# A change to a kernel

A Trainium2 kernel in raw Bass for eight cores. Each change is traced through the code before it is run; then its result is given, and at the end why.

## The inputs

The reference program's inputs, by name, type and shape, before any split over the cores:

~~~text
x: float32 [64, 64, 256]
ctx_2048: float32 [64, 64, 256]
L0_xattn_ln_w: float32 [256]
L0_xattn_ln_b: float32 [256]
L0_xattn_wq: float32 [2048, 256]
L0_xattn_wq_scale: float32 []
L0_xattn_q_in_scale: float32 [256]
L0_xattn_wqx: float32 [2048, 256]
L0_xattn_wqx_scale: float32 []
L0_xattn_qx_in_scale: float32 [256]
L0_xattn_wk: float32 [1024, 256]
L0_xattn_wk_scale: float32 []
L0_xattn_k_in_scale: float32 [256]
L0_xattn_wv: float32 [1024, 256]
L0_xattn_wv_scale: float32 []
L0_xattn_v_in_scale: float32 [256]
L0_xattn_w_kv_x: float32 [2048, 256]
L0_xattn_qln_w: float32 [128]
L0_xattn_qln_b: float32 [128]
L0_xattn_kln_w: float32 [128]
L0_xattn_kln_b: float32 [128]
L0_xattn_qxln_w: float32 [128]
L0_xattn_qxln_b: float32 [128]
L0_xattn_kxln_w: float32 [128]
L0_xattn_kxln_b: float32 [128]
L0_xattn_wproj: float32 [256, 4096]
L0_xattn_proj_w_scale: float32 []
L0_xattn_proj_in_scale: float32 []
L0_xattn_proj_smooth: float32 [4096]
L0_ffn_gate_w: float32 [8, 256]
L0_ffn_w1: float32 [8, 256, 176]
L0_ffn_w3: float32 [8, 256, 176]
L0_ffn_w2: float32 [8, 176, 256]
L0_ffn_sw1: float32 [256, 352]
L0_ffn_sw3: float32 [256, 352]
L0_ffn_sw2: float32 [352, 256]
~~~

## The kernel

This version passes the check below. Parts that the changes do not touch are left out, as marked.

~~~python
from contextlib import ExitStack
import concourse.bass as bass
from concourse import mybir
F32 = mybir.dt.float32
F16 = mybir.dt.float16
BF16 = mybir.dt.bfloat16
U16 = mybir.dt.uint16
ALU = mybir.AluOpType
ACT = mybir.ActivationFunctionType
AX = mybir.AxisListType
P = 128
H = 256
KC = H // P
NH, G = 16, 8
E, I, SI = 8, 176, 352
NE = E + SI // I
FI = NE * I
NU = -(-FI // 256)
NB = -(-FI // 512)
BLK = 512
# ... lines 21 to 23 left out
EPS = 1e-5
# ... lines 25 to 28 left out
V_IN, V_LNW, V_LNB = 0, 8, 10
V_QLN, V_KLN, V_QXLN, V_KXLN = 12, 14, 16, 18
# ... lines 31 to 38 stand in the diff
           (3, "end"): (6,)}
UP_AT_DRAIN = {(0, "mid"): (0,), (0, "late"): (1,), (1, "fill"): (2,), (1, "mid"): (3,), (1, "late"): (4,), (2, "early"): (5,), (2, "late"): (6,)}
# ... lines 41 to 45 left out
GATE_AT_LAST = {(0, "early"): (0,), (0, "mid"): (1, 2), (0, "late"): (3,), (1, "early"): (4,), (1, "mid"): (5,), (1, "late"): (6,)}
DOWN_AT_LAST = {(1, "early"): (0, 1), (1, "mid"): (2,), (1, "late"): (3,), (2, "late"): (4,), (3, "end"): (5, 6)}
# ... lines 48 to 62 stand in the diff
        w_gate = sb("w_gate", [P, KC, E])
        vec = sb("vec", [P, NV])
        ident = sb("ident", [P, P])
        ident16 = sb("ident16", [P, P], BF16)
        expert_rows = sb("expert_rows", [P, 2 * NU * P], BF16)
        tri = sb("tri", [P, E, E])
        minus_half = sb("minus_half", [P, 12])
        inv_in = sb("inv_in", [P, 8])
        inv_smooth = sb("inv_smooth", [P, 32])
# ... lines 72 to 78 stand in the diff
        sigma = sb("sigma", [P, 4])
        isig = sb("isig", [P, 4])
        eps_ty = sb("eps_ty", [P, 4])
        xin = sb("xin", [P, H])
        cin = sb("cin", [P, H])
        xres = sb("xres", [P, H])
# ... lines 85 to 91 stand in the diff
        xs = sb("xs", [P, 4, KC, P], BF16)
        xm = sb("xm", [P, 4, KC, P], BF16)
        xq = sb("xq", [P, 4, KC, P], BF16)
        xp = sb("xp", [P, 4, 2, KC, P], F16)
# ... lines 96 to 103 left out
        vals = sb("vals", [P, 4, BLK])
# ... lines 105 to 125 left out
        g_gt = sb("g_gt", [P, E, E])
        g_eq = sb("g_eq", [P, E, E])
        g_rank = sb("g_rank", [P, E])
        g_sel = sb("g_sel", [P, E])
        comb = sb("comb", [P, E])
        rest = sb("rest", [P, E])
# ... lines 132 to 136 left out
        act_ff = sb("act_ff", [P, DEPTH, 2, P])
        yout = sb("yout", [P, H])
# ... lines 139 to 149 stand in the diff
        apart = sem("apart")
        x_in, c_in, r_in, out_sent = sem("x_in"), sem("cond_in"), sem("res_in"), sem("out_sent")
        z_transposed, c_transposed = sem("z_transposed"), sem("cond_transposed")
        proj_done, qk_transposed, scores_done = sem("proj_done"), sem("qk_transposed"), sem("scores_done")
        p_transposed, pv_done, o_done = sem("p_transposed"), sem("pv_done"), sem("o_done")
        xn_transposed, gate_done, comb_transposed = sem("xn_transposed"), sem("gate_done"), sem("comb_transposed")
        spread_done, up_done, down_done = sem("spread_done"), sem("up_done"), sem("down_done")
        zT_ready, condT_ready, raw_ready, v_ready = sem("zT_ready"), sem("condT_ready"), sem("raw_ready"), sem("v_ready")
        qkT_ready, exp_done, pT_ready, cat_scaled = sem("qkT_ready"), sem("exp_done"), sem("pT_ready"), sem("cat_scaled")
        xnT_ready, gexp_done, combT_ready = sem("xnT_ready"), sem("gate_exp_done"), sem("combT_ready")
        combs_ready, tanh_done = sem("combs_ready"), sem("tanh_done")
        first_in = sem("first_in")
        ln1_step, xqkv_step, xx_step = sem("ln1_step"), sem("xqkv_step"), sem("xx_step")
        stats_done, soft_step, quant_step = sem("stats_done"), sem("soft_step"), sem("quant_step")
        xhat_ready, xhat_act, xhat_pool = sem("xhat_ready"), sem("xhat_act"), sem("xhat_pool")
        o_added, ln2_step, gate_step = sem("o_added"), sem("ln2_step"), sem("gate_step")
        gated, out_ready, comb3_ready = sem("gated"), sem("out_ready"), sem("comb3_ready")
        ln1_pow, ln2_pow, rstd_step, p_ready = sem("ln1_pow"), sem("ln2_pow"), sem("rstd_step"), sem("p_ready")
        x1_kept, act_ready = sem("x1_kept"), sem("act_ready")
        def by(per, t, k):
            return max(0, min(per * t + k, per * TILES))
        def has(t, j=0):
            return 0 <= 4 * t + j < QUADS
# ... lines 173 to 178 left out
        def ups(f, j, place):
            if not ffn(f):
                return ()
            return (UP_AT_LAST if last_tile(f) else UP_AT_DRAIN if in_drain(f) else UP_AT).get((j, place), ())
        def gates(f, j, place):
            if not ffn(f):
                return ()
            return (GATE_AT_LAST if last_tile(f) else GATE_AT_DRAIN if in_drain(f) else UP_AT).get((j, place), ())
        def tanhs(f, j, place):
            if not ffn(f):
                return ()
            return (TANH_AT_LAST if last_tile(f) else TANH_AT_DRAIN if in_drain(f) else UP_AT).get((j, place), ())
        def earlier(u):
            return u + DEPTH * ((NU - 1 - u) // DEPTH)
        def downs(f, j, place):
            if not ffn(f):
                return ()
            return (DOWN_AT_LAST if last_tile(f) else DOWN_AT_DRAIN if in_drain(f) else DOWN_AT).get((j, place), ())
# ... lines 197 to 200 left out
        def up_bank(f, u):
            banks = (V_BANK, P_BANK[1], P_BANK[0], H_BANK) if last_tile(f) else (H_BANK, *P_BANK) if in_drain(f) else (H_BANK,)
            return bank[banks[u % len(banks)]]
# ... lines 204 to 209 left out
        def spread_to(f, q, a, b):
            where = (T_BANK[0], S_BANK, T_BANK[1], T_BANK[0]) if last_tile(f) else (T_BANK[0], Y_BANK, T_BANK[0], T_BANK[0])
            return bank[where[q]][:, P * a:P * b]
        block = es.enter_context(nc.Block())
# ... lines 214 to 229 stand in the diff
                sp.dma_start(cin[:, :], cond[bass.ts(t, P), :]).then_inc(c_in, 16)
            def residual(t):
                sp.wait_ge(o_added, by(4, t - 1, 4))
                sp.dma_start(xres[:, :], x[bass.ts(t, P), :]).then_inc(r_in, 16)
            def tile_loads(t):
# ... lines 235 to 238 left out
                if t < TILES:
                    residual(t)
# ... lines 241 to 249 stand in the diff
            for w, src in enumerate((w1T, w3T)):
# ... lines 251 to 257 stand in the diff
                tile_loads(t)
            sp.wait_ge(out_sent, 16 * TILES)
        @block.gpsimd
        def _(pool):
            done = [0]
            def made(instruction):
# ... lines 264 to 289 stand in the diff
                                        pattern=[[1, 2 * NU * P]], channel_multiplier=-I))
                made(pool.affine_select(out=rows, in_=rows, compare_op=ALU.is_ge, fill=0.0, base=I - 1,
                                        pattern=[[-1, 2 * NU * P]], channel_multiplier=I))
# ... lines 293 to 303 stand in the diff
                    load_proj(0)
                    load_proj(1)
                if (t, j) == (0, 2):
                    load_proj(2)
                    load_proj(3)
                if (t, j) == (0, 3):
# ... lines 310 to 320 stand in the diff
                    pool.wait_ge(p_ready, by(4, t, j))
                    made(pool.affine_select(out=tri[:, :, :], in_=tri[:, :, :], compare_op=ALU.is_ge, fill=0.0, base=-1,
# ... lines 323 to 330 stand in the diff
                def weigh(place):
                    f = t - 2
                    for u in gates(f, j, place):
# ... lines 334 to 339 left out
                        pool.tensor_tensor(act_ff[:, u % DEPTH, :, :], gu[:, u % DEPTH, :, :], combs[:, 2 * u:2 * u + 2, :],
                                           ALU.mult).then_inc(act_ready, 1)
                if ffn(t - 1) and j == 3:
                    pool.wait_ge(ln2_step, by(3, t - 1, 2))
                    pool.sem_inc(apart, 1)
# ... lines 345 to 347 left out
                if has(t, j):
# ... lines 349 to 355 left out
                    pool.tensor_tensor(st_a[:, :], stats[:, b, :, 2], stats[:, b, :, 5], ALU.add).then_inc(rstd_step, 1)
                    pool.tensor_tensor(st_b[:, :], me, mo, ALU.subtract).then_inc(rstd_step, 1)
                    pool.tensor_tensor(minus_mean[:, b, :], me, mo, ALU.add).then_inc(rstd_step, 1)
                    pool.wait_ge(rstd_step, by(44, t, k + 1))
                    pool.tensor_tensor(st_a[:, :], st_a[:, :], eps_head[:, j, :], ALU.add).then_inc(rstd_step, 1)
                    pool.wait_ge(rstd_step, by(44, t, k + 2))
                    pool.tensor_tensor(st_b[:, :], st_b[:, :], st_b[:, :], ALU.mult).then_inc(rstd_step, 1)
# ... lines 363 to 366 left out
                    pool.tensor_scalar(st_b[:, :], st_b[:, :], P / 4.0, 0.0, ALU.mult, ALU.add).then_inc(rstd_step, 1)
                    pool.wait_ge(rstd_step, by(44, t, k + 7))
                    pool.tensor_tensor(st_a[:, :], st_a[:, :], st_b[:, :], ALU.add).then_inc(rstd_step, 1)
# ... lines 370 to 373 left out
                    pool.tensor_tensor(shift[:, b, 4:12], minus_mean[:, b, 4:12], rstd[:, b, 4:12], ALU.mult).then_inc(rstd_step, 1)
                    pool.wait_ge(rstd_step, by(44, t, k + 11))
                    for h in range(8, 12):
                        last = pool.tensor_scalar(raw[:, b, h, :], raw[:, b, h, :], rstd[:, b, h:h + 1], shift[:, b, h:h + 1],
                                                  ALU.mult, ALU.add)
                    last.then_inc(xhat_pool, 1)
                t1, j1 = back(t, j, 1)
                if has(t1, j1):
# ... lines 382 to 385 left out
                    pool.tensor_tensor(probs[:, :, :].rearrange("p g (b t) -> p (g b) t", b=2), ex[:, :, :],
                                       rinv[:, :].unsqueeze(2).broadcast_to([P, 8, 64]), ALU.mult).then_inc(p_ready, 1)
                if j == 0:
                    weigh("early")
# ... lines 390 to 402 stand in the diff
                    pool.sem_inc(apart, 1)
                    pool.tensor_copy(x1keep[:, :], x1[:, :]).then_inc(x1_kept, 1)
                setup_later(t, j)
            run(pool, step)
        @block.scalar
# ... lines 408 to 414 stand in the diff
                t2, j2 = back(t, j, 2)
                cross1 = j1 >= 2
                def evac_T(blk):
                    ln = (V_KXLN if cross1 else V_KLN) if blk == 0 else (V_QXLN if cross1 else V_QLN)
                    act.wait_ge(qk_transposed, by(12, t1, 3 * j1 + blk + 1))
                    if blk == 0:
                        act.wait_ge(scores_done, by(4, t2, j2 + 1))
                    tb = T_BANK[blk % 2]
                    act.activation(qkT[:, 4 * blk:4 * blk + 4, :].rearrange("p a b -> p (a b)"), bank[tb][:, :],
                                   ACT.Identity, scale=ln_scale[:, (ln - V_QLN) // 2:(ln - V_QLN) // 2 + 1],
                                   bias=vec[:, ln + 1:ln + 2]).then_inc(qkT_ready, 1)
                def evac_raw(blk):
                    act.wait_ge(proj_done, by(16, t, 4 * j + blk + 1))
                    act.wait_ge(qk_transposed, by(12, t2, 3 * j2 + blk + 1))
                    act.activation(raw[:, b, 4 * blk:4 * blk + 4, :].rearrange("p a b -> p (a b)"),
                                   bank[P_BANK[blk % 2]][:, :], ACT.Copy).then_inc(raw_ready, 1)
                def evac_values():
# ... lines 432 to 436 left out
                    act.activation(vals[:, j, :], bank[P_BANK[1]][:, :], ACT.Copy, scale=sc).then_inc(v_ready, 1)
# ... lines 438 to 507 left out
                if ffn(t - 2) and j == 0:
                    act.wait_ge(comb_transposed, by(1, t - 2, 1))
                    act.wait_ge(spread_done, by(NB, t - 3, NB))
                    act.activation(combT[:, :], bank[T_BANK[1]][:, 0:64].bitcast(BF16), ACT.Copy).then_inc(combT_ready, 1)
                if has(t1, j1):
                    act.wait_ge(soft_step, by(16, t1, 4 * j1 + 2))
                    act.wait_ge(p_ready, by(4, t2, j2 + 1))
# ... lines 515 to 545 left out
        def _(dve):
            dve.memset(w_up[:, :, :, FI:256 * NU], 0.0).then_inc(pad_zeroed, 1)
# ... lines 548 to 573 stand in the diff
                                           eps_ty[:, ty:ty + 1].unsqueeze(2).broadcast_to([P, 2, h1 - h0]))
                last.then_inc(tab_step, 1)
            def norm_stats(s, per, t, k, src, stat, mv):
                dve.bn_stats(stat[:, :], src[:, :]).then_inc(s, 1)
                dve.wait_ge(s, by(per, t, k + 1))
                dve.sem_inc(apart, 1)
                dve.bn_aggr(mv[:, :], stat[:, :]).then_inc(s, 1)
# ... lines 581 to 600 left out
            def quantise(s, t, src, mask, dst, per, k, wait_dst):
                def clip():
                    dve.tensor_scalar(src, src, FP8_MAX, -FP8_MAX, ALU.min, ALU.max).then_inc(s, 1)
                def binade():
                    dve.wait_ge(s, by(per, t, k + 1))
                    dve.tensor_scalar(mask.bitcast(U16), src.bitcast(U16), 0x7F80, None, ALU.bitwise_and).then_inc(s, 1)
                def magic():
                    dve.wait_ge(s, by(per, t, k + 2))
                    dve.tensor_scalar(mask, mask, FP8_MIN_NORMAL, ROUND3, ALU.max, ALU.mult).then_inc(s, 1)
                def push():
                    dve.wait_ge(s, by(per, t, k + 3))
                    dve.tensor_tensor(src, src, mask, ALU.add).then_inc(s, 1)
                def pull():
                    dve.wait_ge(s, by(per, t, k + 4))
                    wait_dst()
                    dve.tensor_tensor(dst, src, mask, ALU.subtract).then_inc(s, 1)
                return clip, binade, magic, push, pull
            def step(t, j):
# ... lines 619 to 632 left out
                def head_stats(blk):
                    if not has(t, j):
                        return
                    dve.wait_ge(raw_ready, by(12, t, 3 * j + blk + 1))
# ... lines 637 to 663 left out
                def gate_unit(place):
                    fu = t - 2
                    for u in gates(fu, j, place):
# ... lines 667 to 672 left out
                        dve.scalar_tensor_tensor(gated_u, th[:, u % DEPTH, :, :].rearrange(flat), 1.0, up_bank(fu, u)[:, 0:256],
                                                 ALU.add, ALU.mult).then_inc(gated, 1)
# ... lines 675 to 681 left out
                def first_inputs():
                    for i, ty in enumerate((TK, TQ, TV)):
                        scaled_input(ty).then_inc(first_in, 1)
# ... lines 685 to 691 left out
                    dve.sem_inc(xqkv_step, 8)
                if has(t) and has(t + 1) and j == 2:
                    whole = "p a b c -> p (a b c)"
# ... lines 695 to 713 left out
                def rank_before():
                    if due:
                        dve.wait_ge(const_step, 18)
                        dve.wait_ge(gate_step, by(17, t - 2, 7))
                        dve.tensor_tensor(g_eq[:, :, :], g_eq[:, :, :], tri[:, :, :], ALU.mult).then_inc(gate_step, 1)
                def rank_ahead():
                    if due:
                        dve.wait_ge(gate_step, by(17, t - 2, 8))
                        dve.tensor_tensor(g_gt[:, :, :], g_gt[:, :, :], g_eq[:, :, :], ALU.add).then_inc(gate_step, 1)
                def rank_sum():
                    if due:
                        dve.wait_ge(gate_step, by(17, t - 2, 9))
                        dve.tensor_reduce(g_rank[:, :], g_gt[:, :, :], AX.X, ALU.add).then_inc(gate_step, 1)
                def select():
                    if due:
                        dve.wait_ge(gate_step, by(17, t - 2, 10))
                        dve.scalar_tensor_tensor(g_sel[:, :], g_rank[:, :], 1.5, g_sc[:, :], ALU.is_lt,
                                                 ALU.mult).then_inc(gate_step, 1)
                def select_sum():
                    if due:
                        dve.wait_ge(gate_step, by(17, t - 2, 11))
                        dve.tensor_reduce(g_col[:, 3:4], g_sel[:, :], AX.X, ALU.add).then_inc(gate_step, 1)
# ... lines 736 to 739 left out
                def weights():
                    if due:
                        dve.wait_ge(gate_step, by(17, t - 2, 13))
                        dve.tensor_scalar(comb[:, :], g_sel[:, :], g_col[:, 4:5], 0.5, ALU.mult, ALU.mult).then_inc(gate_step, 1)
                def weights_high():
                    if due:
                        dve.wait_ge(gate_step, by(17, t - 2, 14))
                        dve.wait_ge(comb_transposed, by(1, t - 3, 1))
                        dve.tensor_copy(comb3[:, 0, 0:E], comb[:, :]).then_inc(gate_step, 1)
                def weights_rest():
                    if due:
                        dve.wait_ge(gate_step, by(17, t - 2, 15))
                        dve.tensor_tensor(rest[:, :], comb[:, :], comb3[:, 0, 0:E], ALU.subtract).then_inc(gate_step, 1)
                def weights_middle():
                    if due:
                        dve.wait_ge(gate_step, by(17, t - 2, 16))
                        dve.tensor_copy(comb3[:, 1, 0:E], rest[:, :]).then_inc(gate_step, 1)
                def weights_low():
                    if due:
                        dve.wait_ge(gate_step, by(17, t - 2, 17))
                        dve.tensor_tensor(comb3[:, 2, 0:E], rest[:, :], comb3[:, 1, 0:E], ALU.subtract).then_inc(comb3_ready, 1)
# ... lines 761 to 767 left out
                if routing:
                    dve.wait_ge(ln2_pow, by(2, f, 2))
                    dve.wait_ge(xn_transposed, by(1, f - 1, 1))
                    dve.tensor_scalar(xn[:, :], x1[:, :], f_mv[:, 0:1], f_r[:, :], ALU.subtract, ALU.mult).then_inc(ln2_step, 1)
# ... lines 772 to 781 left out
                head_stats(2)
                select_sum()
# ... lines 784 to 802 stand in the diff
                if j == 0:
                    push()
# ... lines 805 to 807 left out
                if has(t1, j1):
                    dve.wait_ge(scores_done, by(4, t1, j1 + 1))
                    dve.tensor_reduce(smax[:, :], sc, AX.X, ALU.max).then_inc(soft_step, 1)
                weights_middle()
                if has(t1, j1):
                    dve.wait_ge(soft_step, by(16, t1, 4 * j1 + 1))
                    dve.wait_ge(exp_done, by(4, t2, j2 + 1))
                    dve.tensor_tensor(shifted[:, :, :], sc, smax[:, :].unsqueeze(2).broadcast_to([P, 8, 64]),
                                      ALU.subtract).then_inc(soft_step, 1)
                weights_low()
# ... lines 818 to 826 stand in the diff
                    normalise()
                if has(t) and j == 0:
                    dve.wait_ge(zT_ready, by(1, t, 1))
                    scaled_input(TX).then_inc(xx_step, 1)
                if has(t + 1) and j == 2:
# ... lines 832 to 834 left out
                    else:
                        for ty in (TQ, TK, TV):
                            last = scaled_input(ty)
                        last.then_inc(xqkv_step, 1)
                if routing:
                    dve.wait_ge(gate_done, by(1, f, 1))
                    dve.tensor_reduce(g_col[:, 0:1], lg, AX.X, ALU.max).then_inc(gate_step, 1)
                if has(t1, j1):
                    dve.wait_ge(exp_done, by(4, t1, j1 + 1))
                    dve.wait_ge(p_ready, by(4, t2, j2 + 1))
                    dve.tensor_reduce(rsum[:, :], ex[:, :, :], AX.X, ALU.add).then_inc(soft_step, 1)
                if routing:
                    dve.wait_ge(gate_step, by(17, f, 1))
                    dve.tensor_scalar(g_sh[:, :], lg, g_col[:, 0:1], None, ALU.subtract).then_inc(gate_step, 1)
# ... lines 849 to 865 left out
                if routing:
                    dve.wait_ge(gexp_done, by(1, f, 1))
                    dve.tensor_reduce(g_col[:, 1:2], g_ex[:, :], AX.X, ALU.add).then_inc(gate_step, 1)
                if routing:
# ... lines 870 to 872 left out
                    dve.tensor_scalar(g_sc[:, :], g_ex[:, :], g_col[:, 2:3], None, ALU.mult).then_inc(gate_step, 1)
# ... lines 874 to 878 left out
                if has(t3, j3):
# ... lines 880 to 886 left out
                    dst = x1 if j3 == 3 else xres
                    dve.scalar_tensor_tensor(dst[:, :], bank[S_BANK][:, 0:H], out_scale[:, :], xres[:, :],
                                             ALU.mult, ALU.add).then_inc(o_added, 1)
# ... lines 890 to 892 left out
                if ffn(f) and j == 2:
                    dve.wait_ge(o_added, by(4, f, 4))
                    dve.wait_ge(ln2_pow, by(2, f - 1, 1))
                    norm_stats(ln2_step, 3, f, 0, x1, f_stat, f_mv)
            run(dve, step)
        @block.tensor
        def _(pe):
            pe.wait_ge(const_step, 3)
            def transposes(dst, src, n):
# ... lines 902 to 907 stand in the diff
                t2, j2 = back(t, j, 2)
                t3, j3 = back(t, j, 3)
                cross = j >= 2
                def transpose_qk(blk):
                    pe.wait_ge((xhat_ready, xhat_act, xhat_pool)[blk], by(4, t1, j1 + 1))
                    if blk == 0:
# ... lines 914 to 930 left out
                    tb = bank[T_BANK[blk % 2]]
                    by_head = tb[:, :].rearrange("p (g b h s) -> p g h b s", g=2, b=2, h=2)
                    for i in range(4):
                        dst = tb[:, i * P:i * P + P] if blk == 0 else by_head[:, i // 2, i % 2]
                        last = nc.tensor.transpose(dst, raw[:, 1 - b, 4 * blk + i, :], ident[:, :])
                    last.then_inc(qk_transposed, 1)
                def project(blk):
                    if blk == 0:
                        pe.wait_ge(raw_ready, by(12, t1, 3 * j1 + 3))
                        if j == 0 and t == 0:
                            pe.wait_ge(first_in, 8)
                        elif j == 0:
# ... lines 943 to 959 stand in the diff
                    if (t, j, blk) == (0, 0, 3):
# ... lines 961 to 977 stand in the diff
                    if half == 0:
                        pe.wait_ge(pT_ready, by(4, t2, j2 + 1))
# ... lines 980 to 989 left out
                def up(u):
# ... lines 991 to 999 left out
                    elif in_drain(fu) and u == 1:
                        pe.wait_ge(raw_ready, by(12, TILES - 1, 12))
                    elif in_drain(fu) and u == 2:
# ... lines 1003 to 1005 left out
                    for w in range(2):
                        for ch in range(2):
                            dst = up_bank(fu, u)[:, 256 * w + P * ch:256 * w + P * ch + P]
                            at = 256 * u + P * ch
# ... lines 1010 to 1013 left out
                def down(fu, u):
# ... lines 1015 to 1051 left out
                if (t, j) == (2, 1):
                    pe.wait_ge(s_wd, 32)
# ... lines 1054 to 1077 left out
                if has(t2, j2):
                    pe.wait_ge(p_ready, by(4, t2, j2 + 1))
                    pe.wait_ge(qkT_ready, by(12, t1, 3 * j1 + 2))
                    transposes(T_BANK[1], lambda i: probs[:, i, :], 4).then_inc(p_transposed, 1)
                if has(t1, j1):
# ... lines 1083 to 1085 left out
                    for g in range(4):
                        for bt in range(2):
                            last = nc.tensor.matmul(bank[S_BANK][:, P * g + 64 * bt:P * g + 64 * bt + 64],
                                                    qkT[:, 4 + 2 * g + bt, :],
# ... lines 1090 to 1096 stand in the diff
                    project(3)
                if has(t) and j == 0:
# ... lines 1099 to 1104 left out
                if ffn(t - 1) and j == 3:
# ... lines 1106 to 1108 left out
                    for c in range(KC):
# ... lines 1110 to 1124 left out
                if has(t3, j3):
                    pe.wait_ge(quant_step, by(20, t3, 5 * j3 + 5))
                    if t3 == 0:
                        pe.wait_ge(s_wp[j3], 16)
# ... lines 1129 to 1145 left out
def kernel(**a):
# ... lines 1147 to 1149 left out
    pre = "L0_xattn_"
    ff = "L0_ffn_"
    a = {k: np.asarray(v) for k, v in a.items()}
    def turned(w):
        return np.ascontiguousarray(w.T)
    def inner(w, s):
        return np.ascontiguousarray(np.concatenate([np.transpose(w, (1, 0, 2)).reshape(H, E * I), s], axis=1))
    def column(v):
        return v.reshape(-1, P).T
    def spread(v):
        return np.broadcast_to(v.reshape(1, 1), (P, 1))
    names = ["q_in_scale", "k_in_scale", "v_in_scale", "qx_in_scale", "ln_w", "ln_b", "qln_w", "qln_b", "kln_w", "kln_b",
             "qxln_w", "qxln_b", "kxln_w", "kxln_b", "proj_smooth"]
# ... lines 1163 to 1175 stand in the diff
    per_core = [{"x": token_share(a["x"], core), "cond": token_share(a["ctx_2048"], core), **shared} for core in range(CORES)]
    nc = bacc.Bacc("TRN2", target_bir_lowering=False, num_devices=1)
    args = [nc.dram_tensor(f"in_{n}", v.shape, mybir.dt.from_np(v.dtype), kind="ExternalInput").ap()
            for n, v in per_core[0].items()]
    out = nc.dram_tensor("out", (TILES * P, H), F32, kind="ExternalOutput").ap()
    bass_xattn_moe(nc, *args, out)
    r = run_bass_kernel_spmd(nc, [{f"in_{n}": v for n, v in arrays.items()} for arrays in per_core],
                             core_ids=list(range(CORES)))
    return np.concatenate([r.results[core]["out"] for core in range(CORES)]).reshape(a["x"].shape)
~~~

## The check

Each version is built for the chip and then run in the instruction-level simulator with its race detector on. The run must end, and the outputs must be finite and agree with the reference within bounds. A version can fail by a data race, a semaphore race, a deadlock, NaN or inf, wrong values, a read of memory that it has not written, or a refusal by the build. The simulator fills memory that was never written with NaN and refuses most reads of bytes that still belong to an earlier tile. The race detector takes semaphore waits and drains, with what follows from them, as order. Queue order serves between TensorE's matmuls and transposes, except in the row-tile case below; on another engine it does not order a compute instruction's write after an earlier compute instruction's read, whatever the distance. It also counts as data races, when nothing orders them, two engines on one PSUM bank and 32-partition quadrant, reads included; two matmuls from different row tiles of one tiling mode into one bank and quadrant; and two Pool instructions in which different Q7 cores both read or both write the same 16 partitions, the cores being counted from each operand's start partition. A wait on an engine's compute instruction covers its earlier compute instructions. Most reads of SBUF or PSUM bytes last written under another tensor's name are refused, padding included.

## Change 1, to the kernel above

~~~diff
--- before.py
+++ after.py
@@ -31,8 +31,8 @@
 V_SMOOTH, V_WS, V_PW, V_PI = 20, 52, 56, 57
 NV = 58
 TQ, TK, TV, TX = range(4)
-ATTN_COLS = 6144
-QKV_AT = {TQ: 0, TK: 2048, TV: 3072, TX: 4096}
+def attn_block(j, blk):
+    return 4 * j + blk if j < 2 else 8 + 2 * (j - 2) + (blk - 1)
 UP_AT = {(0, "mid"): (0,), (1, "early"): (1,), (1, "mid"): (2,), (1, "late"): (3,), (2, "early"): (4,), (2, "mid"): (5,),
          (3, "early"): (6,)}
 DOWN_AT = {(1, "early"): (0,), (1, "mid"): (1,), (1, "late"): (2,), (2, "early"): (3,), (2, "mid"): (4,), (3, "early"): (5,),
@@ -48,15 +48,15 @@
 DEPTH = 4
 def back(t, j, d):
     return t + (j - d) // 4, (j - d) % 4
-def bass_xattn_moe(nc, x, cond, wqT, wkT, wvT, wqxT, wkvT, wprojT, w1T, w3T, w2, gateT, vecs, in_rows, out):
+def bass_xattn_moe(nc, x, cond, w_blocks, kv_blocks, proj_blocks, w1T, w3T, w2, gateT, vecs, out):
     es = ExitStack()
     with es:
         def sb(name, shape, dt=F32):
             return es.enter_context(nc.sbuf_tensor(name, shape, dt))
         def sem(name):
             return es.enter_context(nc.semaphore(name))
-        w_attn = sb("w_attn", [P, KC, ATTN_COLS], F16)
-        w_kv = sb("w_kv", [P, KC, 2048])
+        w_attn = sb("w_attn", [P, 12, KC, BLK], F16)
+        w_kv = sb("w_kv", [P, 2, 2, KC, BLK])
         w_proj = sb("w_proj", [P, 32, H], BF16)
         w_up = sb("w_up", [P, 2, KC, 256 * NU])
         w_down = sb("w_down", [P, 2 * NU, H])
@@ -72,7 +72,9 @@
         ln_scale = sb("ln_scale", [P, 4])
         eps_head = sb("eps_head", [P, 4, 12])
         out_scale = sb("out_scale", [P, 1])
-        scale_rows = sb("scale_rows", [P, 4, H])
+        in_abs = sb("in_abs", [P, 4])
+        peak_row = sb("peak_row", [4, 1])
+        peak_rows = sb("peak_rows", [4, P])
         in_peak = sb("in_peak", [P, 4])
         in_unit = sb("in_unit", [P, 4])
         in_factor = sb("in_factor", [P, 4, KC])
@@ -85,7 +87,6 @@
         ln_stat = sb("ln_stat", [P, 6])
         ln_mv = sb("ln_mv", [P, 2])
         ln_r = sb("ln_r", [P, 1])
-        yln = sb("yln", [P, H])
         zln = sb("zln", [P, H])
         zT = sb("zT", [P, KC, P])
         condT = sb("condT", [P, KC, P])
@@ -139,11 +140,11 @@
         bank = [es.enter_context(nc.psum_tensor(f"bank{i}", [P, 512], F32)) for i in range(8)]
         P_BANK, T_BANK, S_BANK, V_BANK, H_BANK, Y_BANK = (0, 1), (2, 3), 4, 5, 6, 7
         s_vec, s_wd, s_wg = sem("vec_in"), sem("wdown_in"), sem("wgate_in")
-        s_attn = [sem(f"wattn_in{j}") for j in range(4)]
-        s_wkv = [sem(f"wkv_in{j}") for j in range(2)]
+        s_attn = [sem(f"wattn_in{i}") for i in range(12)]
+        s_wkv = [sem(f"wkv_in{i}") for i in range(4)]
         s_wp = [sem(f"wproj_in{j}") for j in range(4)]
         s_up = sem("wup_in")
-        s_rows = sem("scale_rows_in")
+        in_abs_ready, abs_turned, peak_spread = sem("in_abs_ready"), sem("abs_turned"), sem("peak_spread")
         const_step = sem("const_step")
         tab_step = sem("tab_step")
         pad_zeroed = sem("pad_zeroed")
@@ -214,16 +215,15 @@
         @block.sync
         def _(sp):
             sp.dma_start(xin[:, :], x[0:P, :]).then_inc(x_in, 16)
-            sp.dma_start(scale_rows[:, :, :], in_rows.rearrange("p (a n) -> p a n", a=4)).then_inc(s_rows, 16)
             sp.dma_start(vec[:, :], vecs).then_inc(s_vec, 16)
             def load_kv(h):
-                for c0 in (512 * h, 1024 + 512 * h):
-                    sp.dma_start(w_kv[:, :, c0:c0 + BLK], wkvT[:, c0:c0 + BLK].rearrange("(c p) n -> p c n", p=P))\
-                      .then_inc(s_wkv[h], 16)
+                for v in range(2):
+                    sp.dma_start(w_kv[:, h, v, :, :], kv_blocks[2 * h + v, :, :].rearrange("p (c n) -> p c n", c=KC))\
+                      .then_inc(s_wkv[2 * h + v], 16)
             sp.dma_start(cin[:, :], cond[0:P, :]).then_inc(c_in, 16)
             sp.dma_start(xres[:, :], x[0:P, :]).then_inc(r_in, 16)
             def next_input(t):
-                sp.wait_ge(ln1_step, by(6, t, 3))
+                sp.wait_ge(ln1_step, by(3, t, 3))
                 sp.dma_start(xin[:, :], x[bass.ts(t + 1, P), :]).then_inc(x_in, 16)
             def condition(t):
                 sp.wait_ge(c_transposed, by(1, t - 1, 1))
@@ -241,9 +241,9 @@
                 sp.wait_ge(out_ready, by(1, t - 2, 1))
                 sp.dma_start(out[bass.ts(t - 2, P), :], yout[:, :]).then_inc(out_sent, 16)
             next_input(0)
-            sp.wait_ge(s_attn[0], 48)
-            sp.wait_ge(s_attn[1], 48)
+            sp.wait_ge(s_attn[3], 16)
             load_kv(0)
+            sp.wait_ge(s_attn[7], 16)
             load_kv(1)
             condition(1)
             sp.dma_start(w_gate[:, :, :], gateT.rearrange("(c p) n -> p c n", p=P)).then_inc(s_wg, 16)
@@ -251,7 +251,7 @@
                 sp.dma_start(w_up[:, w, :, 0:FI], src.rearrange("(c p) n -> p c n", p=P)).then_inc(s_up, 16)
             next_input(1)
             full = FI // P
-            sp.dma_start(w_down[:, 0:full, :], w2[0:full * P, :].rearrange("(c p) n -> p c n", p=P)).then_inc(s_wd, 16)
+            sp.dma_start(w_down[:, 0:full, :], w2[0:full * P, :].rearrange("(p c) n -> p c n", p=P)).then_inc(s_wd, 16)
             sp.dma_start(w_down[0:FI - full * P, full, :], w2[full * P:FI, :]).then_inc(s_wd, 16)
             residual(1)
             for t in range(2, TILES + 2):
@@ -264,26 +264,20 @@
                 instruction.then_inc(const_step, 1)
                 done[0] += 1
                 pool.wait_ge(const_step, done[0])
-            def load_attn(j, ty, src, c0, n):
-                at = QKV_AT[ty] + c0
-                pool.dma_start(w_attn[:, :, at:at + n], src[:, c0:c0 + n].rearrange("(c p) n -> p c n", p=P))\
-                    .then_inc(s_attn[j], 16)
-            def load_self(h):
-                load_attn(h, TQ, wqT, 1024 * h, 1024)
-                load_attn(h, TK, wkT, 512 * h, 512)
-                load_attn(h, TV, wvT, 512 * h, 512)
+            def load_attn(j, blk):
+                i = attn_block(j, blk)
+                pool.dma_start(w_attn[:, i, :, :], w_blocks[i, :, :].rearrange("p (c n) -> p c n", c=KC)).then_inc(s_attn[i], 16)
             def load_proj(j):
-                pool.dma_start(w_proj[:, 8 * j:8 * j + 8, :], wprojT[1024 * j:1024 * j + 1024, :]
-                               .rearrange("(c p) n -> p c n", p=P)).then_inc(s_wp[j], 16)
+                pool.dma_start(w_proj[:, 8 * j:8 * j + 8, :], proj_blocks[j, :, :].rearrange("p (c n) -> p c n", c=8))\
+                    .then_inc(s_wp[j], 16)
             made(pool.memset(minus_half[:, :], -0.5))
-            load_attn(0, TK, wkT, 0, 512)
-            load_attn(0, TQ, wqT, 0, 1024)
+            load_attn(0, 0)
+            load_attn(0, 1)
             def identity(m):
                 made(pool.memset(m[:, :], 0.0))
                 made(pool.affine_select(out=m[:, :], in_=m[:, :], compare_op=ALU.not_equal, fill=1.0, base=0,
                                         pattern=[[-1, P]], channel_multiplier=1))
             identity(ident)
-            load_attn(0, TV, wvT, 0, 512)
             def expert_band(q):
                 rows = expert_rows[32 * q:32 * q + 32, :]
                 made(pool.affine_select(out=rows, in_=rows, compare_op=ALU.is_ge, fill=0.0, base=0,
@@ -293,11 +287,17 @@
             def setup_later(t, j):
                 if (t, j) == (-1, 0):
                     made(pool.memset(eps_head[:, :, :], P * EPS))
+                    load_attn(0, 2)
+                    load_attn(0, 3)
                 if (t, j) == (-1, 1):
-                    load_self(1)
+                    for blk in range(4):
+                        load_attn(1, blk)
                 if (t, j) == (-1, 2):
-                    load_attn(2, TX, wqxT, 0, 1024)
-                    load_attn(3, TX, wqxT, 1024, 1024)
+                    load_attn(2, 1)
+                    load_attn(2, 2)
+                if (t, j) == (-1, 3):
+                    load_attn(3, 1)
+                    load_attn(3, 2)
                 if (t, j) == (0, 0):
                     made(pool.memset(pT[:, :, :, :], 0.0))
                 if (t, j) == (0, 1):
@@ -310,11 +310,11 @@
                     made(pool.memset(expert_rows[:, :], 1.0))
                     expert_band(0)
                 if (t, j) == (1, 0):
-                    pool.wait_ge(ln1_pow, by(4, t + 1, 2))
+                    pool.wait_ge(ln1_pow, by(2, t + 1, 2))
                     identity(ident16)
                     expert_band(1)
                 if (t, j) == (1, 1):
-                    pool.wait_ge(ln1_pow, by(4, t + 1, 4))
+                    pool.wait_ge(p_ready, by(4, t, j))
                     expert_band(2)
                 if (t, j) == (1, 2):
                     made(pool.memset(tri[:, :, :], 1.0))
@@ -323,8 +323,8 @@
                                             pattern=[[1, E], [-1, E]], channel_multiplier=0))
                     made(pool.memset(comb3[:, :, :], 0.0))
                     made(pool.memset(comb3[:, 0, E:NE], 0.5))
-            def power(s, dst, src, per, t, k):
-                pool.tensor_scalar(dst, src, 1.0, EPS, ALU.mult, ALU.add).then_inc(s, 1)
+            def power(s, dst, src, per, t, k, gain=1.0, eps=EPS):
+                pool.tensor_scalar(dst, src, gain, eps, ALU.mult, ALU.add).then_inc(s, 1)
                 pool.wait_ge(s, by(per, t, k + 1))
                 pool.tensor_tensor(dst, dst, minus_half[:, 0:1], ALU.pow).then_inc(s, 1)
             def step(t, j):
@@ -390,13 +390,9 @@
                 weigh("mid")
                 weigh("late")
                 if has(t + 1) and j == 0:
-                    pool.wait_ge(ln1_step, by(6, t + 1, 2))
+                    pool.wait_ge(ln1_step, by(3, t + 1, 2))
                     pool.sem_inc(apart, 1)
-                    power(ln1_pow, ln_r[:, :], ln_mv[:, 1:2], 4, t + 1, 0)
-                if has(t + 1) and j == 1:
-                    pool.wait_ge(ln1_step, by(6, t + 1, 5))
-                    pool.sem_inc(apart, 1)
-                    power(ln1_pow, ln_r[:, :], ln_mv[:, 1:2], 4, t + 1, 2)
+                    power(ln1_pow, ln_r[:, :], ln_mv[:, 1:2], 2, t + 1, 0, 1.0 + EPS, EPS * EPS)
                 if ffn(t - 1) and not last_tile(t - 1) and j == 3:
                     pool.wait_ge(o_added, by(4, t - 1, 4))
                     pool.wait_ge(out_ready, by(1, t - 2, 1))
@@ -408,7 +404,7 @@
         def _(act):
             act.wait_ge(const_step, 1)
             act.activation(g_ex[:, :], minus_half[:, 0:E], ACT.Exp)
-            act.wait_ge(tab_step, 3)
+            act.wait_ge(tab_step, 1)
             def step(t, j):
                 b = j % 2
                 t1, j1 = back(t, j, 1)
@@ -548,26 +544,29 @@
             dve.memset(w_down[96:128, 2 * NU - 1, :], 0.0).then_inc(pad_zeroed, 1)
             in_scales = vec[:, V_IN:V_IN + 8].rearrange("p (a c) -> p a c", c=KC)
             def peaks():
-                dve.wait_ge(s_rows, 16)
-                dve.tensor_reduce(in_peak[:, :], scale_rows[:, :, :], AX.X, ALU.max, apply_absolute_value=True).then_inc(tab_step, 1)
-            def tables():
-                dve.wait_ge(tab_step, 1)
-                dve.tensor_scalar(in_peak[:, :], in_peak[:, :], 1e-30, None, ALU.max).then_inc(tab_step, 1)
                 dve.wait_ge(s_vec, 16)
+                dve.tensor_reduce(in_abs[:, :], in_scales, AX.X, ALU.max, apply_absolute_value=True).then_inc(in_abs_ready, 1)
                 dve.reciprocal(inv_in[:, :], vec[:, V_IN:V_IN + 8])
                 dve.reciprocal(inv_smooth[:, :], vec[:, V_SMOOTH:V_SMOOTH + 32])
                 dve.tensor_scalar(ln_scale[:, :], vec[:, V_QLN:V_QLN + 8:2], float(P) ** 0.5, None, ALU.mult)
                 dve.tensor_tensor(out_scale[:, :], vec[:, V_PW:V_PW + 1], vec[:, V_PI:V_PI + 1], ALU.mult).then_inc(tab_step, 1)
-                dve.wait_ge(tab_step, 3)
+                dve.wait_ge(abs_turned, 1)
+                dve.tensor_reduce(peak_row[:, :], bank[S_BANK][0:4, 0:P], AX.X, ALU.max).then_inc(tab_step, 1)
+                dve.wait_ge(tab_step, 2)
+                dve.tensor_copy(peak_rows[:, :], peak_row[:, :].broadcast_to([4, P])).then_inc(tab_step, 1)
+            def tables():
+                dve.wait_ge(peak_spread, 1)
+                dve.tensor_scalar(in_peak[:, :], bank[S_BANK][:, P:P + 4], 1e-30, None, ALU.max).then_inc(tab_step, 1)
+                dve.wait_ge(tab_step, 4)
                 dve.reciprocal(in_unit[:, :], in_peak[:, :])
                 dve.tensor_tensor(sigma[:, :], in_peak[:, :], vec[:, V_WS:V_WS + 4], ALU.mult).then_inc(tab_step, 1)
-                dve.wait_ge(tab_step, 4)
+                dve.wait_ge(tab_step, 5)
                 dve.tensor_tensor(in_factor[:, :, :], in_scales, in_unit[:, :].unsqueeze(2).broadcast_to([P, 4, KC]), ALU.mult)
                 dve.reciprocal(isig[:, :], sigma[:, :]).then_inc(tab_step, 1)
-                dve.wait_ge(tab_step, 5)
+                dve.wait_ge(tab_step, 6)
                 dve.scalar_tensor_tensor(eps_ty[:, :], isig[:, :], P * EPS, isig[:, :], ALU.mult, ALU.mult)\
                    .then_inc(tab_step, 1)
-                dve.wait_ge(tab_step, 6)
+                dve.wait_ge(tab_step, 7)
                 dve.wait_ge(const_step, 4)
                 for h0, h1, jj, ty in ((0, 4, 0, TK), (4, 12, 0, TQ), (4, 12, 2, TX)):
                     last = dve.tensor_copy(eps_head[:, jj:jj + 2, h0:h1],
@@ -784,19 +783,9 @@
                 select_inverse()
                 gate_unit("early")
                 if has(t + 1) and j == 1:
-                    dve.wait_ge(ln1_pow, by(4, t + 1, 2))
-                    dve.tensor_scalar(yln[:, :], xin[:, :], ln_mv[:, 0:1], ln_r[:, :], ALU.subtract, ALU.mult).then_inc(ln1_step, 1)
-                if has(t + 1) and j == 2:
-                    dve.wait_ge(ln1_pow, by(4, t + 1, 4))
+                    dve.wait_ge(ln1_pow, by(2, t + 1, 2))
                     dve.wait_ge(z_transposed, by(1, t, 1))
-                    dve.tensor_scalar(zln[:, :], yln[:, :], ln_mv[:, 0:1], ln_r[:, :], ALU.subtract, ALU.mult).then_inc(ln1_step, 1)
-                if has(t + 1) and j == 1:
-                    dve.wait_ge(ln1_step, by(6, t + 1, 3))
-                    dve.bn_stats(ln_stat[:, :], yln[:, :]).then_inc(ln1_step, 1)
-                if has(t + 1) and j == 1:
-                    dve.wait_ge(ln1_step, by(6, t + 1, 4))
-                    dve.sem_inc(apart, 1)
-                    dve.bn_aggr(ln_mv[:, :], ln_stat[:, :]).then_inc(ln1_step, 1)
+                    dve.tensor_scalar(zln[:, :], xin[:, :], ln_mv[:, 0:1], ln_r[:, :], ALU.subtract, ALU.mult).then_inc(ln1_step, 1)
                     if t == -1:
                         tables()
                 weights()
@@ -818,9 +807,9 @@
                 yhi()
                 if has(t + 1) and j == 0:
                     dve.wait_ge(x_in, by(16, t + 1, 16))
-                    dve.wait_ge(ln1_pow, by(4, t, 3))
-                    dve.wait_ge(ln1_step, by(6, t, 6))
-                    norm_stats(ln1_step, 6, t + 1, 0, xin, ln_stat, ln_mv)
+                    dve.wait_ge(ln1_pow, by(2, t, 1))
+                    dve.wait_ge(ln1_step, by(3, t, 3))
+                    norm_stats(ln1_step, 3, t + 1, 0, xin, ln_stat, ln_mv)
                     if t == -1:
                         peaks()
                 if j == 0:
@@ -902,6 +891,11 @@
                 for i in range(n):
                     last = nc.tensor.transpose(bank[dst][:, i * P:i * P + P], src(i), ident[:, :])
                 return last
+            pe.wait_ge(in_abs_ready, 1)
+            nc.tensor.transpose(bank[S_BANK][0:4, 0:P], in_abs[:, :], ident[:, :]).then_inc(abs_turned, 1)
+            pe.wait_ge(tab_step, 3)
+            nc.tensor.matmul(bank[S_BANK][:, P:P + 4], peak_rows[:, :], ident[0:4, 0:4], start=True, stop=True)\
+              .then_inc(peak_spread, 1)
             def step(t, j):
                 b = j % 2
                 t1, j1 = back(t, j, 1)
@@ -943,17 +937,11 @@
                             pe.wait_ge(xqkv_step, by(8, t, 8))
                         if j == 2:
                             pe.wait_ge(condT_ready, by(1, t, 1))
-                        if t == 0 and cross:
-                            pe.wait_ge(s_wkv[j - 2], 32)
-                        elif t == 0:
-                            pe.wait_ge(s_attn[j], 48)
                     elif blk == 1:
                         if (t, j) == (0, 0):
                             pe.wait_ge(first_in, 16)
                         if j == 2:
                             pe.wait_ge(xx_step, by(8, t, 8))
-                        if t == 0 and cross:
-                            pe.wait_ge(s_attn[j], 16)
                         pe.wait_ge(v_ready, by(4, t1, j1 + 1))
                     else:
                         pe.wait_ge(raw_ready, by(12, t, 3 * j + blk - 1))
@@ -961,17 +949,19 @@
                         pe.wait_ge(first_in, 24)
                     dst = bank[P_BANK[blk % 2]][:, :]
                     if cross and blk in (0, 3):
-                        c0 = (1024 if blk == 3 else 0) + 512 * (j % 2)
+                        if t == 0:
+                            pe.wait_ge(s_wkv[2 * (j - 2) + blk // 3], 16)
                         for c in range(KC):
-                            last = nc.tensor.matmul(dst, condT[:, c, :], w_kv[:, c, c0:c0 + BLK],
+                            last = nc.tensor.matmul(dst, condT[:, c, :], w_kv[:, j - 2, blk // 3, c, :],
                                                     start=(c == 0), stop=(c == KC - 1))
                     else:
-                        h = j % 2
-                        ty, c0 = {0: (TK, 512 * h), 3: (TV, 512 * h)}.get(blk, (TX if cross else TQ, 1024 * h + 512 * (blk - 1)))
-                        at = QKV_AT[ty] + c0
+                        ty = {0: TK, 3: TV}.get(blk, TX if cross else TQ)
+                        i = attn_block(j, blk)
+                        if t == 0:
+                            pe.wait_ge(s_attn[i], 16)
                         for c in range(KC):
                             for part in range(2):
-                                last = nc.tensor.matmul(dst, xp[:, ty, part, c, :], w_attn[:, c, at:at + BLK],
+                                last = nc.tensor.matmul(dst, xp[:, ty, part, c, :], w_attn[:, i, c, :],
                                                         start=(c == 0 and part == 0), stop=(c == KC - 1 and part == 1))
                     last.then_inc(proj_done, 1)
                 def values(half):
@@ -1090,7 +1080,7 @@
                                                     qkT[:, g, 64 * bt:64 * bt + 64], start=True, stop=True)
                     last.then_inc(scores_done, 1)
                 if has(t + 1) and j == 2:
-                    pe.wait_ge(ln1_step, by(6, t + 1, 6))
+                    pe.wait_ge(ln1_step, by(3, t + 1, 3))
                     pe.wait_ge(qkT_ready, by(12, t1, 3 * j1 + 3))
                     transposes(T_BANK[0], lambda i: zln[:, i * P:i * P + P], 2).then_inc(z_transposed, 1)
                 if has(t, j):
@@ -1163,13 +1153,22 @@
     scalars = ["wq_scale", "wk_scale", "wv_scale", "wqx_scale", "proj_w_scale", "proj_in_scale"]
     vecs = np.ascontiguousarray(np.concatenate([column(a[pre + n]) for n in names] + [spread(a[pre + n]) for n in scalars],
                                                axis=1))
+    def rows_first(w, c0):
+        return w.T[:, c0:c0 + BLK].reshape(KC, P, BLK).transpose(1, 0, 2).reshape(P, KC * BLK)
+    wq, wk, wv, wx, wkv = (a[pre + n] for n in ("wq", "wk", "wv", "wqx", "w_kv_x"))
+    own = [rows_first(w, c) for h in range(2)
+           for w, c in ((wk, 512 * h), (wq, 1024 * h), (wq, 1024 * h + 512), (wv, 512 * h))]
+    other = [rows_first(wx, 512 * i) for i in range(4)]
+    down = np.concatenate([a[ff + "w2"].reshape(E * I, H), a[ff + "sw2"]], axis=0)
+    whole = FI // P * P
     shared = {
-        "wqT": turned(a[pre + "wq"]), "wkT": turned(a[pre + "wk"]), "wvT": turned(a[pre + "wv"]),
-        "wqxT": turned(a[pre + "wqx"]), "wkvT": turned(a[pre + "w_kv_x"]), "wprojT": turned(a[pre + "wproj"]),
+        "w_blocks": np.ascontiguousarray(np.stack(own + other)),
+        "kv_blocks": np.ascontiguousarray(np.stack([rows_first(wkv, 1024 * v + 512 * h) for h in range(2) for v in range(2)])),
+        "proj_blocks": np.ascontiguousarray(a[pre + "wproj"].T.reshape(4, 8, P, H).transpose(0, 2, 1, 3).reshape(4, P, 8 * H)),
         "w1T": inner(a[ff + "w1"], a[ff + "sw1"]), "w3T": inner(a[ff + "w3"], a[ff + "sw3"]),
-        "w2": np.ascontiguousarray(np.concatenate([a[ff + "w2"].reshape(E * I, H), a[ff + "sw2"]], axis=0)),
+        "w2": np.ascontiguousarray(np.concatenate(
+            [down[:whole].reshape(FI // P, P, H).transpose(1, 0, 2).reshape(whole, H), down[whole:]], axis=0)),
         "gateT": turned(a[ff + "gate_w"]), "vecs": vecs,
-        "in_rows": np.ascontiguousarray(np.broadcast_to(np.concatenate([a[pre + n] for n in names[:4]]).reshape(1, 4 * H), (P, 4 * H))),
     }
     def token_share(v, core):
         return v.reshape(-1, H)[core * TILES * P:(core + 1) * TILES * P]
~~~

### Trace

1. Hunks in order.
- Constants: `attn_block(j, blk)` replaces column offsets.
- Signature: three block inputs enter and `in_rows` goes. `w_attn` becomes [P,12,2,512] F16 and `w_kv` [P,2,2,2,512].
- `scale_rows` and `yln` go; `in_abs`, `peak_row`, `peak_rows` come.
- Semaphores: 12 `s_attn`, 4 `s_wkv`, three new ones for the peaks.
- SP: kv loads, `ln1_step` per 3, new `w_down` view.
- Pool: block loads, `ln1_pow` per 2, a wait before `expert_band(2)`, `power` with gain and eps.
- ACT: `tab_step` 3 becomes 1.
- DVE: peaks and tables renumbered, one LN pass writes `zln` at j=1.
- PE: a transpose and a matmul into S_BANK at the start, per-block weight waits.
- Host: repacked arrays.

2. `attn_block`. (0,0..3) gives 0..3, (1,0..3) gives 4..7, (2,1)=8, (2,2)=9, (3,1)=10, (3,2)=11. The host's `own` lists wk 512h, wq 1024h, wq 1024h+512, wv 512h, so index 4h+blk matches the old columns. `other` is wqx at 512i: block 10 is column 1024, formerly 1024·1+0. These agree. `rows_first` puts row c·128+p at [p, c·512+n], and the load reads "p (c n)", so chunk c lands in `w_attn[:, i, c, :]`. The F32 to F16 cast stays on the Pool queue, where the Trainium skill's DMA page requires casts to be.

3. kv. Host index 2h+v holds columns 1024v+512h. SP writes `w_kv[:, h, v]` from 2h+v with semaphore 2h+v. PE reads `w_kv[:, j-2, blk//3]` and waits on `s_wkv[2*(j-2)+blk//3]`: (3,3) gives 3, columns 1536, formerly 1024+512. Each semaphore takes one increment of 16, and each wait asks for 16.

4. proj and down. `reshape(4,8,P,H).transpose(0,2,1,3)` stores row 1024j+128c+p at [j, p, c], read back as "p (c n)" with c=8. For down, FI=10·176=1760, full=13, whole=1664. Host row p·13+c is `down[128c+p]`, and "(p c) n" with p=128 puts it at partition p, chunk c. The remaining 96 rows are untouched. Argument order follows the dict: w_blocks, kv_blocks, proj_blocks, w1T, w3T, w2, gateT, vecs, as in the signature.

5. Are all weight loads issued before something blocks on them? Pool issues blocks 0,1 up front, 2,3 at (-1,0), 4..7 at (-1,1), 8,9 at (-1,2), 10,11 at (-1,3). Its only printed early wait is `ln1_step` by(3,0,2)=2, which DVE supplies at (-1,0) before `peaks()`. SP waits for `s_attn[3]` and `s_attn[7]` after `next_input(0)`, which needs `ln1_step` 3 from DVE at (-1,1). Neither depends on SP's later loads. PE waits 16 on each block at t=0 before its first use, and later tiles follow on the same engine.

6. Startup cycle between DVE and PE? DVE: `s_vec` 16, reduce of [P,4,2] into `in_abs` increments `in_abs_ready`. PE: `const_step` 3 (minus_half, ident memset, ident select), then `in_abs_ready`, then transpose, `abs_turned`=1. DVE: `tab_step` 1 at `out_scale`, waits `abs_turned`, `peak_row` gives 2, waits 2, copy gives 3. PE waits 3, matmul, `peak_spread`=1. DVE tables at (-1,1) wait for it. Every producer precedes its consumer, and Pool's first three `made` need no other engine.

7. Operands. Transpose: in [128,4], identity [128,128], output partitions 0..3 of 128 fp32 columns. Matmul: K=4, stationary [4,128], moving `ident[0:4,0:4]`, output [128,4], out[m,n]=peak_row[n]. That is the maximum over all partitions and both chunks, on every partition, equal to the old row reduce. PSUM outputs are fp32 in one bank. `start=True` clears the bank's bits, and no group is open there. Each DVE op has one PSUM input, so that limit holds.

8. Does S_BANK collide? The DVE read of columns 0..127 ends before `tab_step` 3, for which the matmul waits. DVE's read of columns 128..131 is at `tab_step` 4. The next PE write to S_BANK is the scores at (0,1), behind `qkT_ready`, behind projections that need `first_in`. DVE issues `first_in` after `tables()`, whose own waits reach 7, so the bank read has completed by then. The row tiles of the matmul and transpose also have semaphores between them.

9. `tab_step` numbering: 4 in_peak, 5 sigma, 6 in_factor/isig, 7 eps_ty, 8 eps_head. Each wait in `tables` names the preceding one. ACT's wait of 1 covers `ln_scale` and `out_scale`, and through `s_vec` also `vec`. Could an unseen wait of 7 now pass before eps_head? Pool reads `eps_head` in the head statistics. Their inputs come from DVE `bn_stats` issued after the tables, but the line that waits for them is left out; a completion wait there would cover the copies. The table's own wait of 7 covers `in_factor`.

10. LN arithmetic. Two passes give (x−m)/sqrt(v+e), then division by sqrt(v/(v+e)+e). The product is (x−m)/sqrt(v(1+e)+e²). `power` receives gain 1+EPS and EPS², so the values match up to rounding.

11. LN counts. Tile 0: stats 1, aggr 2, zln 3; pow 1, 2. Middle tile t+1=2 at (1,0): DVE waits `ln1_pow` by(2,1,1)=3, so Pool's read of the old `ln_mv` is done, and `ln1_step` by(3,1,3)=6, so old zln is done. Pool waits 8, whose arrival implies 6, so `ln_r` may be overwritten. DVE zln waits pow 6 and `z_transposed` 2; the latter comes from PE at (0,2). The last tile has the same form, with no count above per·TILES. SP reloads `xin` only after count 3t+3, the last reader. PE waits for the same count before transposing `zln`.

12. Removed waits. On DVE, the yln self-wait and the second aggr go; `ln_stat` and `ln_mv` reuse is closed by `ln1_step` by(3,t,3). On Pool, the j=1 power and its self-wait go. `expert_band(2)` starts at partition 64, so core counting differs from the full-width instructions before it. The new wait is `p_ready` by(4,1,1)=5, and at (1,1) the probs multiply for (1,0) makes the fifth increment earlier in the same step. `weigh` and `x1keep` are idle there, so nothing printed sits unwaited between. At (1,0) `ln1_pow` 6 is met by the power for tile 2. There is no self-deadlock.

13. Resources. SBUF shrinks (4 KiB and 1 KiB go, about half a KiB comes). Semaphores grow by twelve; the printed list comes to 84, of the 256 on the core, of which some are reserved. DVE rewrites no new buffer; `peak_row` and `peak_rows` are written once and read after waits.

14. Weighing. No fault follows from the printed lines. The riskiest new access is DVE's read of S_BANK columns 128..131 beside later score matmuls; `dve.wait_ge(peak_spread, 1)` and the `first_in` chain order it. What remains open is an unseen `tab_step` consumer or an unseen reliance on a removed self-wait. The forecast is a pass.

Verdict before the run: it passes the check (chance of passing: 86 in 100).

### Result

The version passed the check. It also gave the right result on a Trainium2 chip.

## Why change 1 passed

A near version failed with a data race:

~~~text
RaceCondition: Serialization hazard (Pool instruction with Q7 core 4 reading SBUF partitions 64-79 then Pool instruction with Q7 core 0 reading SBUF partitions 64-79): the earlier instruction is Pool instruction #134 and engine Pool is only synchronized with Pool instructions through #129 when the current instruction issues; two Q7 cores both reading, or both writing, the same 16 SBUF partitions at the same time can corrupt data and hang the Pool engine (seen on trn2 hardware). Make the Pool engine wait for the earlier instruction's completion before it issues the current one.
Earlier instruction:
[cut]
~~~

From that version to this one:

~~~diff
--- before.py
+++ after.py
@@ -315,4 +315,5 @@
                     expert_band(1)
                 if (t, j) == (1, 1):
+                    pool.wait_ge(p_ready, by(4, t, j))
                     expert_band(2)
                 if (t, j) == (1, 2):
~~~

The easiest place to break is Pool at (1,1). `expert_band(2)` starts at partition 64. By the message's rule, with cores counted from the operand's start, core 0 serves partitions 64-79. In a full-width instruction starting at 0, core 4 serves them. Pool's queue does not hold the cores together, so a completion wait must stand between the two.

The earlier kernel had `pool.wait_ge(ln1_pow, by(4, t + 1, 4))` there, fed by the second power at j=1. The change deletes that power and puts `pool.wait_ge(p_ready, by(4, t, j))` in its place. With t=1, j=1 it asks for 5: four from tile 0 and one from the `probs` multiply for (1,0), issued earlier in the same step. A wait on that multiply also covers the Pool compute instructions before it.

The near version lacks exactly this line. Its message has core 4 and then core 0 reading partitions 64-79, with Pool synchronised through #129 while #134 is the earlier instruction. #134 is likely that multiply, behind the four `raw` normalisations; the message's instruction text is cut.

The new LN chain holds separately: `by(3, t, 3)` and `by(2, t, 1)` guard `ln_stat` and `ln_mv` across tiles.

The trace in hindsight. The forecast was right, and step 12 decided it: its count of 5 and the (1,0) multiply recount correctly, and the near version's race confirms the hazard it closed. Step 5 is false in "Its only printed early wait is `ln1_step` by(3,0,2)=2": `made` also waits `const_step` after each instruction, and `power` waits `ln1_pow` after its first. These are fed by Pool's own earlier instructions, so the conclusion stands. Step 8's "DVE issues `first_in` after `tables()`" rests on left-out lines, since the call of `first_inputs()` is not printed. Step 9 left the `eps_head` reader open, also for left-out lines. The pass settles both doubts for the simulator's check. The step 13 sums recount: 5 KiB out, 532 bytes in, semaphores up by twelve.

To carry over. When a change deletes a Pool instruction together with the wait on it, check each later Pool instruction whose operand starts at another partition: where different Q7 cores both read or both write the same 16 partitions in it and in an earlier Pool instruction, a completion wait or an explicit drain must still cover the earlier one.
